# A change to a kernel

A Trainium2 kernel in raw Bass. Each change is traced through the code before it is run; then its result is given, and at the end why.

## The inputs

The reference program's inputs, by name, type and shape:

~~~text
x: float32 [4, 256, 256]
itok_BxS_13_99985: int32 [4, 256]
ctx_2048: float32 [4, 256, 256]
L0_ffn_Wg: float32 [8, 256]
L0_ffn_W1: float32 [8, 176, 256]
L0_ffn_W2: float32 [8, 176, 256]
L0_ffn_W3: float32 [8, 256, 176]
~~~

## The kernel

This version passes the check below.

~~~python
from contextlib import ExitStack
import concourse.bass as bass
from concourse import mybir
from concourse.alu_op_type import AluOpType as ALU
F32 = mybir.dt.float32
F32R = mybir.dt.float32r
I32 = mybir.dt.int32
U32 = mybir.dt.uint32
ACT = mybir.ActivationFunctionType
P = 128
TOKENS, D = 1024, 256
TILES = TOKENS // P
HALF_TILES = TILES // 2
HALF = HALF_TILES * P
KD = D // P
VOCAB, EXPERTS1, FF1 = 12500, 4, 256
EXPERTS2, FF2 = 8, 176
CHUNKS = (EXPERTS1 * FF1 // P, EXPERTS2 * FF2 // P)
ROWS = (P // EXPERTS1, P // EXPERTS2)
UP_COLS = (KD * P, 2 * KD * P)
PIECE = tuple(n + D for n in UP_COLS)
EPS = 1e-5
PER_EXPERT = VOCAB // EXPERTS1
LAG = 3
BUFFERS = 3
DVE_TILES = 2
RING = 5
WARM = 24
STEPS = [(b, h, c) for b in range(2) for h in range(2) for c in range(CHUNKS[b])]
FIRST = {(b, h): STEPS.index((b, h, 0)) for b in range(2) for h in range(2)}
LAST = {(b, h): FIRST[b, h] + CHUNKS[b] - 1 for b in range(2) for h in range(2)}
NSTEPS = len(STEPS)
WAYS = ((0, 1), (1, 0), (1, 1))
WAY_START = {(0, 1): 0, (1, 0): LAST[0, 0] + 1, (1, 1): LAST[0, 1] + 1}
STAGES = {
    "sum": (None, 1, 2),
    "statistics": (None, 2, 3),
    "inverse_deviation": (1, 3, 4),
    "normalise": (4, 3, 4),
    "transpose_tokens": ((7, 0), (6, 0), (6, 1)),
    "tokens_hi": (7, 5, 6),
    "tokens_lo": (6, 4, 6),
    "scores": (None, (7, 0), (7, 0)),
    "score_rows": (None, 7, 7),
    "transpose_scores": (None, (8, 0), (8, 0)),
    "best_two": (None, 7, 8),
    "tanh": (None, 7, 8),
    "softmax": (None, 7, 8),
    "transpose_gates": ((3, 0), (9, 0), (10, 1)),
    "gates_out": (2, 8, 9),
}
FIRST_PIECES = 4
SPLIT_AT = {1: ((0, 4), (0, 5)), 2: ((0, 6),), 3: ((0, 7),)}
SPLIT_AT |= {q: ((1, c),) for c, q in enumerate((6, 8, 10, 14))}
SPLIT_AT |= {FIRST[1, 0] + c - 4: ((1, c),) for c in range(4, CHUNKS[1])}
VECTOR_LO = ((0, 0), (0, 5), (0, 6), (0, 7))
LATE_LO = (1, 3)
ROUTER_STEP = 10
def due(stage, q, slot=None):
    found = []
    for way, at in zip(WAYS, STAGES[stage]):
        if at is not None and at == ((q - WAY_START[way]) if slot is None else (q - WAY_START[way], slot)):
            found.append(way)
    return found
C_IDENT, C_IOTA = 0, P
CONSTS = P + EXPERTS2
def ffn_moe(nc, x, token_ids, weights1, weights2, router, consts, out):
    x_v = x.rearrange("(p t) d -> p t d", t=TILES)
    out_v = out.rearrange("(p t) d -> p t d", t=TILES)
    ctx = ExitStack()
    with ctx:
        def sb(name, shape, dt=F32):
            return ctx.enter_context(nc.sbuf_tensor(name, shape, dt))
        def sem(name):
            return ctx.enter_context(nc.semaphore(name))
        x_sb = sb("x_sb", [P, TILES, D])
        x2_sb = sb("x2_sb", [P, TILES, D])
        norm = sb("norm", [P, HALF_TILES, D])
        out_sb = x_sb
        ids_sb = sb("ids_sb", [P, TILES], I32)
        consts_sb = sb("consts_sb", [P, CONSTS])
        router_raw = sb("router_raw", [P, KD, EXPERTS2])
        router_hl = sb("router_hl", [P, KD, 2, EXPERTS2], F32R)
        raw = sb("raw", [P, RING, PIECE[1]])
        warm_sb = sb("warm_sb", [P, HALF], mybir.dt.bfloat16)
        w_hi = (sb("w_hi1", [P, CHUNKS[0], PIECE[0]], F32R), sb("w_hi2", [P, CHUNKS[1], PIECE[1]], F32R))
        w_lo = (sb("w_lo1", [P, CHUNKS[0], PIECE[0]], F32R), sb("w_lo2", [P, CHUNKS[1], PIECE[1]], F32R))
        hT_hi = sb("hT_hi", [P, 2, KD, HALF], F32R)
        hT_lo = sb("hT_lo", [P, 2, KD, HALF], F32R)
        gate = sb("gate", [P, 2, HALF])
        gate_rows = sb("gate_rows", [P, TILES, P])
        silu = sb("silu", [P, BUFFERS, HALF])
        gated = sb("gated", [P, BUFFERS, HALF])
        act = sb("act", [P, BUFFERS, HALF])
        act_hi = sb("act_hi", [P, BUFFERS, HALF], F32R)
        act_lo = sb("act_lo", [P, BUFFERS, HALF], F32R)
        reached = sb("reached", [P, EXPERTS1 + 1, TILES])
        one_hot = sb("one_hot", [P, EXPERTS1, TILES])
        stats = sb("stats", [P, TILES, 6])
        mv = sb("mv", [P, TILES, 2])
        var = sb("var", [P, TILES])
        rstd = sb("rstd", [P, TILES])
        shift = sb("shift", [P, TILES])
        minus_mean = sb("minus_mean", [P, TILES])
        minus_half = sb("minus_half", [P, TILES])
        score_part = sb("score_part", [P, HALF_TILES, EXPERTS2])
        score = sb("score", [P, HALF_TILES, EXPERTS2])
        top = sb("top", [P, HALF_TILES, 8])
        top_i = sb("top_i", [P, HALF_TILES, 8], U32)
        score_rows = sb("score_rows", [2 * EXPERTS2, HALF])
        gap = sb("gap", [P, HALF_TILES])
        th = sb("th", [P, HALF_TILES])
        prob = sb("prob", [P, 2, HALF_TILES])
        pick = sb("pick", [P, 2, HALF_TILES, EXPERTS2])
        w_tok = sb("w_tok", [P, HALF_TILES, EXPERTS2])
        z = [ctx.enter_context(nc.psum_tensor(f"z{i}", [P, HALF], F32)) for i in range(4)]
        y = [[ctx.enter_context(nc.psum_tensor(f"y{h}{i}", [P, 2 * D], F32)) for i in range(2)] for h in range(2)]
        x_in = [sem(f"x_in{i}") for i in range(TILES // 2)]
        ids_in, consts_in, router_in = sem("ids_in"), sem("consts_in"), sem("router_in")
        w_in = [[sem(f"w_in{b}_{c}") for c in range(CHUNKS[b])] for b in range(2)]
        w_hi_done, w_lo_pool, w_lo_vector = sem("w_hi_done"), sem("w_lo_pool"), sem("w_lo_vector")
        router_hi_done, router_lo_done = sem("router_hi_done"), sem("router_lo_done")
        reached_done, one_hot_done, gate_rows_done = sem("reached_done"), sem("one_hot_done"), sem("gate_rows_done")
        gate_T, gate_done = sem("gate_T"), sem("gate_done")
        var_done, rstd_done = sem("var_done"), sem("rstd_done")
        norm_done, norm_T = sem("norm_done"), sem("norm_T")
        shift_done, norm_act = sem("shift_done"), sem("norm_act")
        hT_hi_done, hT_lo_done = sem("hT_hi_done"), sem("hT_lo_done")
        scored, score_rows_done, scores_T = sem("scored"), sem("score_rows_done"), sem("scores_T")
        gap_done, th_done = sem("gap_done"), sem("th_done")
        up_done, silu_done, gated_done, act_done = sem("up_done"), sem("silu_done"), sem("gated_done"), sem("act_done")
        act_hi_done, act_lo_done = sem("act_hi_done"), sem("act_lo_done")
        down_done, last_tiles, tile_ready = sem("down_done"), sem("last_tiles"), sem("tile_ready")
        warm_in, x2_done, out_ready, stored = sem("warm_in"), sem("x2_done"), sem("out_ready"), sem("stored")
        vector_chain = sem("vector_chain")
        block = ctx.enter_context(nc.Block())
        ident = consts_sb[:, C_IDENT:C_IDENT + P]
        iota = consts_sb[:, C_IOTA:C_IOTA + EXPERTS2]
        def piece_no(b, c):
            return b * CHUNKS[0] + c + 1
        def wait_lo(engine, b, c):
            vector = [p for p in VECTOR_LO if p <= (b, c)]
            if (b, c) in VECTOR_LO:
                engine.wait_ge(w_lo_vector, len(vector))
            else:
                engine.wait_ge(w_lo_pool, piece_no(b, c) - len(vector))
        def raw_piece(b, c):
            return raw[:, (piece_no(b, c) - 1) % RING, 0:PIECE[b]]
        def ln_no(b, h):
            return 2 * b + h
        LN_PARTS = ((0, range(0, 2)), (0, range(2, 4)), (1, range(4, 8)), (2, range(0, 4)), (3, range(4, 8)))
        def ln_part_no(n, t):
            return [i for i, (m, tiles) in enumerate(LN_PARTS) if m == n and t in tiles][0] + 1
        def gate_bank(b, h):
            return y[1][h] if b == 0 else y[h][0]
        def z_banks(q):
            return [z[q % 4]] if STEPS[q][0] == 0 else z[2 * (q % 2):2 * (q % 2) + 2]
        def tiles_of(h):
            return range(h * HALF_TILES, (h + 1) * HALF_TILES)
        @block.sync
        def _(sp):
            def load_piece(b, c):
                if piece_no(b, c) > RING:
                    n = piece_no(b, c) - RING - 1
                    wait_lo(sp, *((0, n) if n < CHUNKS[0] else (1, n - CHUNKS[0])))
                sp.dma_start(raw_piece(b, c), (weights1, weights2)[b][:, c, :]).then_inc(w_in[b][c], 16)
            def load_x(i):
                sp.dma_start(x_sb[:, 2 * i:2 * i + 2, :], x_v[:, 2 * i:2 * i + 2, :]).then_inc(x_in[i], 16)
            load_x(0)
            load_x(1)
            sp.dma_start(consts_sb[:], consts).then_inc(consts_in, 16)
            for c in range(3):
                load_piece(0, c)
            load_x(2)
            load_x(3)
            for c in range(3, CHUNKS[0]):
                load_piece(0, c)
            sp.dma_start(router_raw[:], router).then_inc(router_in, 16)
            for c in range(CHUNKS[1]):
                load_piece(1, c)
            for pair in range(TILES // 4):
                sp.wait_ge(out_ready, pair + 1)
                tiles = slice(2 * pair, 2 * pair + 2)
                sp.dma_start(out_v[:, tiles, :], out_sb[:, tiles, :]).then_inc(stored, 16)
            for i in (0, 2):
                t = HALF_TILES + i
                sp.wait_ge(tile_ready, i + 1)
                sp.dma_start(out_v[:, t, :], out_sb[:, t, :]).then_inc(stored, 16)
            sp.wait_ge(stored, 16 * (TILES // 4 + HALF_TILES))
        @block.gpsimd
        def _(pool):
            def weight_lo(b, c):
                pool.wait_ge(w_hi_done, piece_no(b, c))
                nc.gpsimd.tensor_tensor(w_lo[b][:, c, :], raw_piece(b, c), w_hi[b][:, c, :].bitcast(F32),
                                        ALU.subtract).then_inc(w_lo_pool, 1)
            def inverse_deviation(b, h):
                for part, (n, tiles) in enumerate(LN_PARTS):
                    if n == ln_no(b, h):
                        pool.wait_ge(var_done, part + 1)
                        cols = slice(tiles.start, tiles.stop)
                        nc.gpsimd.tensor_tensor(rstd[:, cols], var[:, cols], minus_half[:, cols], ALU.pow)\
                            .then_inc(rstd_done, 1)
            def scaled_mean(b, h):
                pool.wait_ge(rstd_done, ln_part_no(ln_no(b, h), h * HALF_TILES))
                cols = slice(h * HALF_TILES + DVE_TILES, (h + 1) * HALF_TILES)
                nc.gpsimd.tensor_tensor(shift[:, cols], minus_mean[:, cols], rstd[:, cols], ALU.mult).then_inc(shift_done, 1)
            nc.gpsimd.memset(minus_half[:], -0.5).then_inc(reached_done, 1)
            nc.gpsimd.memset(reached[:, 0, :], 1.0).then_inc(reached_done, 1)
            nc.gpsimd.memset(reached[:, EXPERTS1, :], 0.0).then_inc(reached_done, 1)
            pool.wait_ge(ids_in, 16)
            for e in range(1, EXPERTS1):
                nc.gpsimd.tensor_scalar(reached[:, e, :], ids_sb[:], float(e * PER_EXPERT), None, ALU.is_ge)\
                    .then_inc(reached_done, 1)
            pool.wait_ge(reached_done, EXPERTS1 + 2)
            nc.gpsimd.tensor_tensor(one_hot[:], reached[:, 0:EXPERTS1, :], reached[:, 1:, :], ALU.subtract)\
                .then_inc(one_hot_done, 1)
            inverse_deviation(0, 0)
            pool.wait_ge(w_lo_vector, 1)
            for c in range(FIRST_PIECES):
                if (0, c) not in VECTOR_LO:
                    weight_lo(0, c)
            for q, (b, h, c) in enumerate(STEPS):
                if b == 0:
                    pool.wait_ge(silu_done, q + 1)
                    if q >= BUFFERS:
                        pool.wait_ge(act_done, q - BUFFERS + 1)
                    if c == 0:
                        pool.wait_ge(gate_done, ln_no(b, h) + 1)
                    nc.gpsimd.tensor_tensor(gated[:, q % BUFFERS, :], silu[:, q % BUFFERS, :], gate[:, h, :], ALU.mult)\
                        .then_inc(gated_done, 1)
                for bb, hh in due("inverse_deviation", q):
                    inverse_deviation(bb, hh)
                    scaled_mean(bb, hh)
                if LATE_LO in SPLIT_AT.get(q - 1, ()):
                    weight_lo(*LATE_LO)
                for piece in SPLIT_AT.get(q, ()):
                    if piece not in VECTOR_LO and piece != LATE_LO:
                        weight_lo(*piece)
        @block.scalar
        def _(act_e):
            def weight_hi(b, c):
                act_e.wait_ge(w_in[b][c], 16)
                nc.scalar.copy(w_hi[b][:, c, :], raw_piece(b, c)).then_inc(w_hi_done, 1)
            def tokens_hi(b, h):
                for k in range(KD):
                    act_e.wait_ge(norm_T, KD * ln_no(b, h) + k + 1)
                    if b == 1 and k == 0:
                        act_e.wait_ge(up_done, LAST[0, h] + 1)
                    nc.scalar.copy(hT_hi[:, h, k, :], y[h][k][:]).then_inc(hT_hi_done, 1)
            def normalise_rest(b, h, src):
                act_e.wait_ge(shift_done, ln_no(b, h))
                act_e.wait_ge(rstd_done, ln_part_no(ln_no(b, h), h * HALF_TILES))
                act_e.wait_ge(norm_T, KD * ln_no(b, h))
                for i in range(DVE_TILES, HALF_TILES):
                    t = h * HALF_TILES + i
                    nc.scalar.activation(norm[:, i, :], src[:, t, :], ACT.Identity, bias=shift[:, t:t + 1],
                                         scale=rstd[:, t:t + 1]).then_inc(norm_act, 1)
            def gates_out(b, h):
                act_e.wait_ge(gate_T, ln_no(b, h) + 1)
                if b == 1:
                    act_e.wait_ge(gated_done, LAST[0, h] + 1)
                nc.scalar.copy(gate[:, h, :], gate_bank(b, h)[:]).then_inc(gate_done, 1)
            def round_act(q):
                act_e.wait_ge(act_done, q + 1)
                if q >= BUFFERS:
                    act_e.wait_ge(down_done, q - BUFFERS + 1)
                nc.scalar.copy(act_hi[:, q % BUFFERS, :], act[:, q % BUFFERS, :]).then_inc(act_hi_done, 1)
            def spread_gates(h):
                t0 = h * HALF_TILES
                rows = gate_rows[:, t0:t0 + HALF_TILES, :].rearrange("p t (e r) -> p t e r", r=ROWS[0])
                picks = one_hot[:, :, t0:t0 + HALF_TILES].rearrange("p e t -> p t e").unsqueeze(3)
                nc.scalar.copy(rows, picks.to_broadcast([P, HALF_TILES, EXPERTS1, ROWS[0]]))\
                    .then_inc(gate_rows_done, 1)
            act_e.dma_start(ids_sb[:], token_ids).then_inc(ids_in, 16)
            nc.scalar.preload_act_table(ACT.Silu)
            weight_hi(0, 0)
            act_e.wait_ge(one_hot_done, 1)
            spread_gates(0)
            weight_hi(0, 1)
            weight_hi(0, 2)
            tokens_hi(0, 0)
            weight_hi(0, 3)
            gates_out(0, 0)
            spread_gates(1)
            for q, (b, h, c) in enumerate(STEPS):
                act_e.wait_ge(up_done, q + 1)
                if q >= BUFFERS:
                    act_e.wait_ge(act_done, q - BUFFERS + 1)
                nc.scalar.activation(silu[:, q % BUFFERS, :], z_banks(q)[0][:], ACT.Silu).then_inc(silu_done, 1)
                first_tokens = [way for way in due("tokens_hi", q) if way != (1, 1)]
                for way in first_tokens:
                    tokens_hi(*way)
                if q >= 1:
                    round_act(q - 1)
                if q == ROUTER_STEP:
                    act_e.wait_ge(router_in, 16)
                    nc.scalar.copy(router_hl[:, :, 0, :], router_raw[:]).then_inc(router_hi_done, 1)
                if not first_tokens:
                    for way in due("tokens_hi", q):
                        tokens_hi(*way)
                for _, hh in due("score_rows", q):
                    act_e.wait_ge(scored, hh + 1)
                    nc.scalar.copy(score_rows[:], y[hh][0][0:2 * EXPERTS2, :]).then_inc(score_rows_done, 1)
                for _, hh in due("tanh", q):
                    act_e.wait_ge(gap_done, hh + 1)
                    nc.scalar.activation(th[:], gap[:], ACT.Tanh, scale=0.5).then_inc(th_done, 1)
                for way in due("gates_out", q):
                    gates_out(*way)
                for piece in SPLIT_AT.get(q, ()):
                    weight_hi(*piece)
                for bb, hh in due("normalise", q):
                    normalise_rest(bb, hh, (x_sb, x2_sb)[bb])
            round_act(NSTEPS - 1)
            for i in (1, 3):
                t = HALF_TILES + i
                act_e.wait_ge(tile_ready, i + 1)
                act_e.dma_start(out_v[:, t, :], out_sb[:, t, :]).then_inc(stored, 16)
        @block.vector
        def _(dve):
            chain = [0]
            def link(ins):
                chain[0] += 1
                ins.then_inc(vector_chain, 1)
                dve.wait_ge(vector_chain, chain[0])
            def statistics(b, h, src):
                for n, tiles in LN_PARTS:
                    if n == ln_no(b, h):
                        for t in tiles:
                            if b == 0 and t % 2 == 0:
                                dve.wait_ge(x_in[t // 2], 16)
                            last = nc.vector.bn_stats(stats[:, t, :], src[:, t, :])
                        link(last)
                        for t in tiles:
                            last = nc.vector.bn_aggr(mv[:, t, :], stats[:, t, :])
                        link(last)
                        cols = slice(tiles.start, tiles.stop)
                        if ln_no(b, h):
                            nc.vector.tensor_scalar(minus_mean[:, cols], mv[:, cols, 0], -1.0, None, ALU.mult)
                        nc.vector.tensor_scalar(var[:, cols], mv[:, cols, 1], EPS, None, ALU.add).then_inc(var_done, 1)
            def normalise(b, h, src):
                if ln_no(b, h):
                    dve.wait_ge(norm_T, KD * ln_no(b, h))
                for i, t in list(enumerate(tiles_of(h)))[:DVE_TILES if ln_no(b, h) else HALF_TILES]:
                    dve.wait_ge(rstd_done, ln_part_no(ln_no(b, h), t))
                    nc.vector.tensor_scalar(norm[:, i, :], src[:, t, :], mv[:, t, 0:1], rstd[:, t:t + 1],
                                            ALU.subtract, ALU.mult).then_inc(norm_done, 1)
            def tokens_lo(b, h):
                for k in range(KD):
                    dve.wait_ge(hT_hi_done, KD * ln_no(b, h) + k + 1)
                    nc.vector.tensor_tensor(hT_lo[:, h, k, :], y[h][k][:], hT_hi[:, h, k, :].bitcast(F32),
                                            ALU.subtract).then_inc(hT_lo_done, 1)
            def add_bank(h, i, src, dst, done):
                t = h * HALF_TILES + 2 * i
                nc.vector.tensor_tensor(dst[:, t:t + 2, :].rearrange("p t d -> p (t d)"), y[h][i][:],
                                        src[:, t:t + 2, :].rearrange("p t d -> p (t d)"), ALU.add).then_inc(done, 1)
            def add_block(b, h, src, dst, done):
                dve.wait_ge(down_done, LAST[b, h] + 1)
                for i in range(2):
                    add_bank(h, i, src, dst, done)
            def best_two(h):
                dve.wait_ge(scores_T, h + 1)
                sc = y[h][1][:, 0:HALF_TILES * 2 * EXPERTS2].rearrange("p (t a e) -> p t a e", a=2, e=EXPERTS2)
                link(nc.vector.tensor_copy(score_part[:], sc[:, :, 1, :]))
                link(nc.vector.tensor_tensor(score[:], sc[:, :, 0, :], score_part[:], ALU.add))
                for i in range(HALF_TILES):
                    last = nc.vector.max(top[:, i, :], score[:, i, :])
                link(last)
                for i in range(HALF_TILES):
                    last = nc.vector.max_index(top_i[:, i, :], top[:, i, :], score[:, i, :])
                link(last)
                nc.vector.tensor_tensor(gap[:], top[:, :, 1], top[:, :, 0], ALU.subtract).then_inc(gap_done, 1)
                for j in range(2):
                    last = nc.vector.tensor_tensor(
                        pick[:, j, :, :], iota.unsqueeze(1).to_broadcast([P, HALF_TILES, EXPERTS2]),
                        top_i[:, :, j:j + 1].to_broadcast([P, HALF_TILES, EXPERTS2]), ALU.is_equal)
                link(last)
            def softmax_gates(h):
                dve.wait_ge(th_done, h + 1)
                for j, s in enumerate((-0.5, 0.5)):
                    last = nc.vector.tensor_scalar(prob[:, j, :], th[:], s, 0.5, ALU.mult, ALU.add)
                link(last)
                for j in range(2):
                    last = nc.vector.tensor_tensor(
                        pick[:, j, :, :], pick[:, j, :, :],
                        prob[:, j, :].unsqueeze(2).to_broadcast([P, HALF_TILES, EXPERTS2]), ALU.mult)
                link(last)
                link(nc.vector.tensor_tensor(w_tok[:], pick[:, 0, :, :], pick[:, 1, :, :], ALU.add))
                for i, t in enumerate(tiles_of(h)):
                    nc.vector.tensor_copy(gate_rows[:, t, :].rearrange("p (e r) -> p e r", r=ROWS[1]),
                                          w_tok[:, i, :].unsqueeze(2).to_broadcast([P, EXPERTS2, ROWS[1]]))\
                        .then_inc(gate_rows_done, 1)
            def act_low(q):
                dve.wait_ge(act_hi_done, q + 1)
                if q >= BUFFERS:
                    dve.wait_ge(down_done, q - BUFFERS + 1)
                i = q % BUFFERS
                nc.vector.tensor_tensor(act_lo[:, i, :], act[:, i, :], act_hi[:, i, :].bitcast(F32), ALU.subtract)\
                    .then_inc(act_lo_done, 1)
            def weight_lo(b, c):
                dve.wait_ge(w_hi_done, piece_no(b, c))
                nc.vector.tensor_tensor(w_lo[b][:, c, :], raw_piece(b, c), w_hi[b][:, c, :].bitcast(F32),
                                        ALU.subtract).then_inc(w_lo_vector, 1)
            nc.vector.memset(warm_sb[:], 0.0).then_inc(warm_in, 1)
            statistics(0, 0, x_sb)
            normalise(0, 0, x_sb)
            for c in range(FIRST_PIECES):
                if (0, c) in VECTOR_LO:
                    weight_lo(0, c)
            tokens_lo(0, 0)
            statistics(0, 1, x_sb)
            for q, (b, h, c) in enumerate(STEPS):
                i = q % BUFFERS
                if b == 1:
                    dve.wait_ge(up_done, q + 1)
                    if c == 0:
                        dve.wait_ge(gate_done, ln_no(b, h) + 1)
                    nc.vector.tensor_tensor(gated[:, i, :], gate[:, h, :], z_banks(q)[1][:], ALU.mult)\
                        .then_inc(gated_done, 1)
                if q >= 1:
                    act_low(q - 1)
                dve.wait_ge(gated_done, q + 1)
                if b == 1:
                    dve.wait_ge(silu_done, q + 1)
                factor = z_banks(q)[0][:] if b == 0 else silu[:, i, :]
                nc.vector.tensor_tensor(act[:, i, :], gated[:, i, :], factor, ALU.mult).then_inc(act_done, 1)
                for piece in SPLIT_AT.get(q, ()):
                    if piece in VECTOR_LO:
                        weight_lo(*piece)
                if q == ROUTER_STEP:
                    dve.wait_ge(router_hi_done, 1)
                    nc.vector.tensor_tensor(router_hl[:, :, 1, :], router_raw[:], router_hl[:, :, 0, :].bitcast(F32),
                                            ALU.subtract).then_inc(router_lo_done, 1)
                for _, hh in due("sum", q):
                    add_block(0, hh, x_sb, x2_sb, x2_done)
                for _, hh in due("statistics", q):
                    dve.wait_ge(x2_done, 2 * hh + 2)
                    statistics(1, hh, x2_sb)
                for bb, hh in due("normalise", q):
                    normalise(bb, hh, (x_sb, x2_sb)[bb])
                for way in due("tokens_lo", q):
                    tokens_lo(*way)
                for _, hh in due("best_two", q):
                    best_two(hh)
                for _, hh in due("softmax", q):
                    softmax_gates(hh)
                if q == LAST[1, 0] + LAG + 1:
                    add_block(1, 0, x2_sb, out_sb, out_ready)
            act_low(NSTEPS - 1)
            for i in range(HALF_TILES):
                t = HALF_TILES + i
                dve.wait_ge(last_tiles, 2 * (i // 2) + 2)
                nc.vector.tensor_tensor(out_sb[:, t, :], y[1][i // 2][:, (i % 2) * D:(i % 2 + 1) * D], x2_sb[:, t, :],
                                        ALU.add).then_inc(tile_ready, 1)
        @block.tensor
        def _(pe):
            def transpose_gates(b, h, bank):
                for i, t in enumerate(tiles_of(h)):
                    pe.wait_ge(gate_rows_done, h + 1 if b == 0 else 2 + t + 1)
                    last = nc.tensor.transpose(bank[:, i * P:(i + 1) * P], gate_rows[:, t, :], ident)
                last.then_inc(gate_T, 1)
            def transpose_tokens(b, h):
                for k in range(KD):
                    for i in range(HALF_TILES):
                        n = ln_no(b, h)
                        if n == 0:
                            pe.wait_ge(norm_done, i + 1)
                        elif i < DVE_TILES:
                            pe.wait_ge(norm_done, HALF_TILES + DVE_TILES * (n - 1) + i + 1)
                        else:
                            pe.wait_ge(norm_act, (HALF_TILES - DVE_TILES) * (n - 1) + i - DVE_TILES + 1)
                        last = nc.tensor.transpose(y[h][k][:, i * P:(i + 1) * P], norm[:, i, k * P:(k + 1) * P], ident)
                    last.then_inc(norm_T, 1)
            def route_scores(h):
                pe.wait_ge(hT_hi_done, KD * ln_no(1, h) + KD)
                pe.wait_ge(router_lo_done, 1)
                pe.wait_ge(hT_lo_done, KD * ln_no(1, h) + 1)
                for k in range(KD):
                    nc.tensor.matmul(y[h][0][0:2 * EXPERTS2, :], router_hl[:, k, :, :].rearrange("p a e -> p (a e)"),
                                     hT_hi[:, h, k, :], start=(k == 0), stop=False, skip_group_check=True)
                pe.wait_ge(hT_lo_done, KD * ln_no(1, h) + KD)
                for k in range(KD):
                    last = nc.tensor.matmul(y[h][0][0:EXPERTS2, :], router_hl[:, k, 0, :], hT_lo[:, h, k, :],
                                            start=False, stop=(k == KD - 1), skip_group_check=True)
                last.then_inc(scored, 1)
            def transpose_scores(h):
                pe.wait_ge(score_rows_done, h + 1)
                for i in range(HALF_TILES):
                    last = nc.tensor.transpose(y[h][1][:, i * 2 * EXPERTS2:(i + 1) * 2 * EXPERTS2],
                                               score_rows[:, i * P:(i + 1) * P], ident[0:2 * EXPERTS2, 0:2 * EXPERTS2])
                last.then_inc(scores_T, 1)
            def up(q):
                b, h, c = STEPS[q]
                wait_lo(pe, b, c)
                if q >= len(z) and b == 0:
                    pe.wait_ge(act_done, q - len(z) + 1)
                elif b == 1 and q < FIRST[1, 0] + 2:
                    pe.wait_ge(act_done, 2 * q - FIRST[1, 0] - 2)
                elif b == 1:
                    pe.wait_ge(silu_done, q - 1)
                    pe.wait_ge(gated_done, q - 1)
                for m, bank in enumerate(z_banks(q)):
                    def product(w, tokens, k, **flags):
                        cols = slice((m * KD + k) * P, (m * KD + k + 1) * P)
                        return nc.tensor.matmul(bank[:], w[b][:, c, cols], tokens[:, h, k, :], **flags)
                    for k in range(KD):
                        if c == 0 and m == 0:
                            pe.wait_ge(hT_hi_done, KD * ln_no(b, h) + k + 1)
                        product(w_hi, hT_hi, k, start=(k == 0), stop=False)
                        product(w_lo, hT_hi, k, start=False, stop=False)
                    for k in range(KD):
                        if c == 0 and m == 0:
                            pe.wait_ge(hT_lo_done, KD * ln_no(b, h) + k + 1)
                        last = product(w_hi, hT_lo, k, start=False, stop=(k == KD - 1))
                last.then_inc(up_done, 1)
            def down(q):
                b, h, c = STEPS[q]
                pe.wait_ge(act_lo_done, q + 1)
                wd = slice(UP_COLS[b], PIECE[b])
                for i in range(HALF_TILES):
                    rows = slice(i * P, (i + 1) * P)
                    o = y[h][i // 2][:, (i % 2) * D:(i % 2 + 1) * D]
                    first = c == 0 and i % 2 == 0
                    for j, (a, w) in enumerate(((act_lo, w_hi), (act_hi, w_lo), (act_hi, w_hi))):
                        last = nc.tensor.matmul(o, a[:, q % BUFFERS, rows], w[b][:, c, wd], start=(first and j == 0),
                                                stop=(c == CHUNKS[b] - 1 and j == 2), skip_group_check=True)
                    if q == NSTEPS - 1:
                        last.then_inc(last_tiles, 1)
                if q < NSTEPS - 1:
                    last.then_inc(down_done, 1)
            def warm():
                for _ in range(WARM):
                    nc.tensor.matmul(z[3][:], warm_sb[:, 0:P], warm_sb[:], start=True, stop=True)
            def stages(q, slot):
                for way in due("transpose_gates", q, slot):
                    transpose_gates(*way, gate_bank(*way))
                for bb, hh in due("transpose_tokens", q, slot):
                    if bb == 0:
                        pe.wait_ge(gate_done, 2)
                    else:
                        pe.wait_ge(x2_done, 2 * hh + 2)
                    transpose_tokens(bb, hh)
                for _, hh in due("scores", q, slot):
                    route_scores(hh)
                for _, hh in due("transpose_scores", q, slot):
                    transpose_scores(hh)
            pe.wait_ge(warm_in, 1)
            warm()
            pe.wait_ge(consts_in, 16)
            transpose_gates(0, 0, gate_bank(0, 0))
            transpose_tokens(0, 0)
            for q in range(NSTEPS + LAG):
                if q < NSTEPS:
                    up(q)
                stages(q, 0)
                if q >= LAG:
                    b, h, c = STEPS[q - LAG]
                    if c == 0:
                        if b == 0:
                            pe.wait_ge(hT_lo_done, KD * ln_no(0, h) + KD)
                        else:
                            pe.wait_ge(gate_done, ln_no(1, h) + 1)
                    down(q - LAG)
                stages(q, 1)
def kernel(x, itok_BxS_13_99985, ctx_2048, L0_ffn_Wg, L0_ffn_W1, L0_ffn_W2, L0_ffn_W3):
    import numpy as np
    import concourse.bacc as bacc
    from concourse.bass_utils import run_bass_kernel_spmd
    c1, c2 = CHUNKS
    ctx = np.asarray(ctx_2048)
    up1 = ctx.reshape(EXPERTS1, c1, ROWS[0], KD, P).transpose(4, 1, 3, 0, 2).reshape(P, c1, KD * P)
    down1 = ctx.reshape(EXPERTS1, D, c1, ROWS[0]).transpose(0, 3, 2, 1).reshape(P, c1, D)
    ups2 = [np.asarray(w).reshape(EXPERTS2, c2, ROWS[1], KD, P).transpose(4, 1, 3, 0, 2).reshape(P, c2, KD * P)
            for w in (L0_ffn_W1, L0_ffn_W2)]
    down2 = np.asarray(L0_ffn_W3).reshape(EXPERTS2, D, c2, ROWS[1]).transpose(0, 3, 2, 1).reshape(P, c2, D)
    consts = np.zeros((P, CONSTS), np.float32)
    consts[:, C_IDENT:C_IDENT + P] = np.eye(P)
    consts[:, C_IOTA:] = np.arange(EXPERTS2)
    arrays = {
        "x_dram": np.ascontiguousarray(np.asarray(x).reshape(TOKENS, D)),
        "token_ids_dram": np.ascontiguousarray(np.asarray(itok_BxS_13_99985).reshape(P, TILES)),
        "weights1_dram": np.ascontiguousarray(np.concatenate([up1, down1], axis=2)),
        "weights2_dram": np.ascontiguousarray(np.concatenate([*ups2, down2], axis=2)),
        "router_dram": np.ascontiguousarray(np.asarray(L0_ffn_Wg).reshape(EXPERTS2, KD, P).transpose(2, 1, 0)),
        "consts_dram": consts,
    }
    nc = bacc.Bacc("TRN2", target_bir_lowering=False, num_devices=1)
    ins = [nc.dram_tensor(n, a.shape, mybir.dt.from_np(a.dtype), kind="ExternalInput").ap() for n, a in arrays.items()]
    out = nc.dram_tensor("out_dram", (TOKENS, D), F32, kind="ExternalOutput").ap()
    ffn_moe(nc, *ins, out)
    r = run_bass_kernel_spmd(nc, [arrays], core_ids=[0])
    return r.results[0]["out_dram"].reshape(np.asarray(x).shape)
~~~

## The check

Each version is built for the chip and then run in the instruction-level simulator with its race detector on. The run must end, and the outputs must be finite and agree with the reference within bounds. A version can fail by a data race, a semaphore race, a deadlock, NaN or inf, wrong values, a read of memory that it has not written, or a refusal by the build. The simulator fills memory that was never written with NaN and refuses most reads of bytes that still belong to an earlier tile. The race detector takes semaphore waits and drains, with what follows from them, as order. Queue order serves between TensorE's matmuls and transposes, except in the row-tile case below; on another engine it does not order a compute instruction's write after an earlier compute instruction's read, whatever the distance. It also counts as data races, when nothing orders them, two engines on one PSUM bank and 32-partition quadrant, reads included; two matmuls from different row tiles of one tiling mode into one bank and quadrant; and two Pool instructions in which different Q7 cores both read or both write the same 16 partitions, the cores being counted from each operand's start partition. A wait on an engine's compute instruction covers its earlier compute instructions. Most reads of SBUF or PSUM bytes last written under another tensor's name are refused, padding included.

## Change 1, to the kernel above

~~~diff
--- before.py
+++ after.py
@@ -35,12 +35,12 @@
 STAGES = {
     "sum": (None, 1, 2),
     "statistics": (None, 2, 3),
-    "inverse_deviation": (1, 3, 4),
+    "inverse_deviation": (2, 3, 4),
     "normalise": (4, 3, 4),
     "transpose_tokens": ((7, 0), (6, 0), (6, 1)),
     "tokens_hi": (7, 5, 6),
     "tokens_lo": (6, 4, 6),
-    "scores": (None, (7, 0), (7, 0)),
+    "scores": (None, (7, 0), (7, 1)),
     "score_rows": (None, 7, 7),
     "transpose_scores": (None, (8, 0), (8, 0)),
     "best_two": (None, 7, 8),
@@ -155,6 +155,8 @@
             return y[1][h] if b == 0 else y[h][0]
         def z_banks(q):
             return [z[q % 4]] if STEPS[q][0] == 0 else z[2 * (q % 2):2 * (q % 2) + 2]
+        def act_place(q):
+            return z_banks(q)[0][:] if STEPS[q][0] == 0 else act[:, q % BUFFERS, :]
         def tiles_of(h):
             return range(h * HALF_TILES, (h + 1) * HALF_TILES)
         @block.sync
@@ -264,7 +266,7 @@
                 act_e.wait_ge(act_done, q + 1)
                 if q >= BUFFERS:
                     act_e.wait_ge(down_done, q - BUFFERS + 1)
-                nc.scalar.copy(act_hi[:, q % BUFFERS, :], act[:, q % BUFFERS, :]).then_inc(act_hi_done, 1)
+                nc.scalar.copy(act_hi[:, q % BUFFERS, :], act_place(q)).then_inc(act_hi_done, 1)
             def spread_gates(h):
                 t0 = h * HALF_TILES
                 rows = gate_rows[:, t0:t0 + HALF_TILES, :].rearrange("p t (e r) -> p t e r", r=ROWS[0])
@@ -394,7 +396,7 @@
                 if q >= BUFFERS:
                     dve.wait_ge(down_done, q - BUFFERS + 1)
                 i = q % BUFFERS
-                nc.vector.tensor_tensor(act_lo[:, i, :], act[:, i, :], act_hi[:, i, :].bitcast(F32), ALU.subtract)\
+                nc.vector.tensor_tensor(act_lo[:, i, :], act_place(q), act_hi[:, i, :].bitcast(F32), ALU.subtract)\
                     .then_inc(act_lo_done, 1)
             def weight_lo(b, c):
                 dve.wait_ge(w_hi_done, piece_no(b, c))
@@ -410,19 +412,21 @@
             statistics(0, 1, x_sb)
             for q, (b, h, c) in enumerate(STEPS):
                 i = q % BUFFERS
+                if q == FIRST[1, 0]:
+                    act_low(q - 1)
                 if b == 1:
                     dve.wait_ge(up_done, q + 1)
                     if c == 0:
                         dve.wait_ge(gate_done, ln_no(b, h) + 1)
-                    nc.vector.tensor_tensor(gated[:, i, :], gate[:, h, :], z_banks(q)[1][:], ALU.mult)\
+                    nc.vector.tensor_tensor(z_banks(q)[1][:], gate[:, h, :], z_banks(q)[1][:], ALU.mult)\
                         .then_inc(gated_done, 1)
-                if q >= 1:
+                if q >= 1 and q != FIRST[1, 0]:
                     act_low(q - 1)
                 dve.wait_ge(gated_done, q + 1)
                 if b == 1:
                     dve.wait_ge(silu_done, q + 1)
-                factor = z_banks(q)[0][:] if b == 0 else silu[:, i, :]
-                nc.vector.tensor_tensor(act[:, i, :], gated[:, i, :], factor, ALU.mult).then_inc(act_done, 1)
+                factors = (gated[:, i, :], z_banks(q)[0][:]) if b == 0 else (z_banks(q)[1][:], silu[:, i, :])
+                nc.vector.tensor_tensor(act_place(q), *factors, ALU.mult).then_inc(act_done, 1)
                 for piece in SPLIT_AT.get(q, ()):
                     if piece in VECTOR_LO:
                         weight_lo(*piece)
@@ -492,12 +496,11 @@
                 b, h, c = STEPS[q]
                 wait_lo(pe, b, c)
                 if q >= len(z) and b == 0:
-                    pe.wait_ge(act_done, q - len(z) + 1)
+                    pe.wait_ge(act_lo_done, q - len(z) + 1)
                 elif b == 1 and q < FIRST[1, 0] + 2:
-                    pe.wait_ge(act_done, 2 * q - FIRST[1, 0] - 2)
+                    pe.wait_ge(act_lo_done, 2 * q - FIRST[1, 0] - 2)
                 elif b == 1:
-                    pe.wait_ge(silu_done, q - 1)
-                    pe.wait_ge(gated_done, q - 1)
+                    pe.wait_ge(act_done, q - 1)
                 for m, bank in enumerate(z_banks(q)):
                     def product(w, tokens, k, **flags):
                         cols = slice((m * KD + k) * P, (m * KD + k + 1) * P)
~~~

### Trace

1. The diff in order:
 - `inverse_deviation` for way (0,1) moves from Pool step 1 to 2 (`rstd`, `shift`, `rstd_done`, `shift_done`).
 - `scores` for (1,1) moves from (23, slot 0) to (23, slot 1), after `down(20)` (bank `y[1][0]`, `scored`).
 - `act_place`: block 0 puts `act` into PSUM bank `z[q % 4]`; block 1 keeps SBUF `act`.
 - `round_act` and `act_low` read `act_place(q)`.
 - The DVE loop runs `act_low(15)` first at q=16. Block 1 `gated` goes in place into `z_banks(q)[1]`. `act` takes new factors and destination.
 - `up` waits: block 0 and q=16, 17 use `act_lo_done`; later steps use `act_done >= q-1` in place of `silu_done` and `gated_done`.

2. Constants: CHUNKS are (8, 11), NSTEPS is 38, FIRST is 0, 8, 16, 27 and LAST is 7, 15, 26, 37. WAY_START is 0, 8, 16.

3. Does the later Pool inverse starve anyone? `var_done` 3 comes from `statistics(0, 1)`, before the DVE loop. Pool at q=2 needs only `silu_done` 3. The consumers are DVE `normalise` at q=4 (`rstd_done` 3) and ACT `normalise_rest` at q=4 (`shift_done` 1). Pool's gated(3) needs `act_done` 1 and nothing from step 4. Pool still issues the LN parts in order 1 to 5, so every threshold keeps its meaning. `minus_mean` is written before the `var` instruction, whose increment Pool waits on. No cycle here.

4. Operand legality. Block 0 act reads `gated` (SBUF) and z (PSUM) and writes z in fp32. Block 1 gated reads `gate` (SBUF) and z[1]; act reads z[1] and `silu` (SBUF). `act_low` reads z and `act_hi` (SBUF). Each has at most one PSUM tensor input, the Trainium skill's PSUM limit for VectorE, and writes to PSUM are 4-byte. Pool's gated remains SBUF only. In-place operands coincide exactly, with no partial overlap.

5. Block 0 bank life, q=0 on z[0]. PE raises `up_done` 1; ACT silu reads z[0] and raises `silu_done` 1; Pool gated waits on that and raises `gated_done` 1; DVE waits `gated_done >= q + 1` and overwrites z[0], raising `act_done` 1. ACT `round_act(0)` waits `act_done` 1 and raises `act_hi_done` 1; DVE `act_low(0)` waits for that and raises `act_lo_done` 1. PE up(4) waits `act_lo_done >= 1`. Could ACT still be reading when PE restarts the bank? The chain through `act_hi_done` closes it. The bank has one user at a time.

6. Handover. up(16) uses z[0], z[1], last used by 12 and 13; it waits 2*16-18=14, so act_low(13) is done. up(17) uses z[2], z[3], last used by 14 and 15, and waits 16, so act_low(15) is done. Is there a deadlock, since DVE at q=16 waits `gate_done` 3, ACT's `gates_out` at q=16 waits `gate_T` 3, and PE transposes those gates at (17,0), after up(17)? The new `if q == FIRST[1, 0]: act_low(q - 1)` stands before those DVE waits. It needs `act_hi_done` 16, from ACT's `round_act(15)` at q=16, which precedes `gates_out`; that needs `up_done` 17, where up(16) asks only `act_lo_done` 14 (DVE q=14). It also needs `down_done` 13, and down(12) runs at PE q=15. So up(17) can run, then the transposes, then the gates. The second call is skipped by `q != FIRST[1, 0]`, so counts stay one per step.

7. Block 1 banks. up(18) waits `act_done` 17, thus act(16). Does that cover ACT's silu(16) read of z[0] and the in-place write to z[1]? DVE waits `silu_done >= 17` and `gated_done >= 17` before act(16), and act(16) is the last reader of z[1]. Middle: up(26) waits 25, act(24). Last: up(37) waits 36, act(35), on the same bank pair. Both removed waits are implied. While DVE writes z[1] of a step, ACT reads z[0] of it: separate full-bank tensors, so no collision.

8. SBUF `act` slots. act(16), act(17), act(18) are the first writes under that name, and only steps with b=1 read it, after `act_done`. act(19) overwrites slot 1: ACT's read of 16 is covered by `act_hi_done` 17, awaited in act_low(16); DVE's own read by the wait on `gated_done` 20, whose instruction follows act_low(16). Block 1 no longer writes SBUF `gated`, and nothing in block 1 reads it.

9. Tighter waits against the forward-looking stalls:
 - DVE q=6 `tokens_lo` needs ACT q=7 and PE (7,0); up(7) wants `act_lo_done` 4 and DVE has issued 6. It also needs `gate_done` 2, from ACT q=2 with PE (3,0), where up(3) has no such wait.
 - DVE q=9 sum wants down(7) at PE q=10; up(10) wants 7, down(7) wants 8, and 9 are available.
 - DVE q=12 `tokens_lo` needs PE (14,0); up(14) wants 11, and 12 are available.
 - DVE q=15 `best_two` needs PE (16,0); up(16) wants 14, down(12) wants 13, and 15 are available.
 - DVE q=18 sum needs down(15) at PE q=18: `act_lo_done` 16, present.
 - ACT q=25 `gates_out` needs PE (26,1): up(26) wants `act_done` 25, and down(23) wants `act_lo_done` 24, both from DVE q=24.
 None of these waits returns to its waiter.

10. Scores at (23,1). ACT q=23 waits `scored` 2 after `round_act(22)`. PE reaches it through down(20), needing `act_lo_done` 21 from DVE q=21. Then (24,0) follows up(24), needing `act_done` 23 from DVE q=22. `route_scores` waits `hT_lo_done` 7 before writing `y[1][0]`, after ACT and DVE left that bank; down(20) writes `y[0]`. `transpose_scores` stays after it.

11. Semaphores: `act_lo_done` comes from DVE alone, in order. `gated_done` changes from Pool to DVE after 16, and DVE already waited for 16 at act(15), so each threshold has one meaning. DVE writes leave the written bits alone, and each `up` starts with `start=(k == 0)`, so the in-place product cannot leak into the next sum.

12. Forecast: no fault found. The riskiest new access is PE restarting a z bank that now holds `act`, with the q=16 handover beside it; the `act_lo_done` waits and the early `act_low(q - 1)` close both. A pass is expected.

Verdict before the run: it passes the check (chance of passing: 90 in 100).

### Result

The version passed the check. It also gave the right result on a Trainium2 chip.

## Why change 1 passed

A near version deadlocked:

~~~text
DeadlockException: Deadlock detected!
simulate(): machine quiescent with 50 timeline(s) still parked — deadlock:
  core 0 I-1416: parked on SemWait { wait: SyncWait { sync_type: semaphore, id: 154, ant_name: Some("act_lo_done"), wait_mode: sem_ge_imm, wait_value: Some(16), wait_reg: None }, receive_overhead_ns: 29 }
  core 0 I-1438: parked on Dev
~~~

From that version to this one:

~~~diff
--- before.py
+++ after.py
@@ -413,4 +413,6 @@
             for q, (b, h, c) in enumerate(STEPS):
                 i = q % BUFFERS
+                if q == FIRST[1, 0]:
+                    act_low(q - 1)
                 if b == 1:
                     dve.wait_ge(up_done, q + 1)
@@ -419,5 +421,5 @@
                     nc.vector.tensor_tensor(z_banks(q)[1][:], gate[:, h, :], z_banks(q)[1][:], ALU.mult)\
                         .then_inc(gated_done, 1)
-                if q >= 1:
+                if q >= 1 and q != FIRST[1, 0]:
                     act_low(q - 1)
                 dve.wait_ge(gated_done, q + 1)
~~~

The tightest place is the handover at q=16. `up(17)` reuses z[2] and z[3], which now hold the act values of steps 14 and 15, so its wait `pe.wait_ge(act_lo_done, 2 * q - FIRST[1, 0] - 2)` asks for 16, which only `act_low(15)` supplies.

TensorE transposes the gates of (1, 0) at step 17, slot 0, after `up(17)`. ACT's `gates_out` needs that transpose, and VectorE at q=16 waits `gate_done` 3. In this version the early call under `if q == FIRST[1, 0]:` issues `act_low(15)` before that wait. It needs `act_hi_done` 16, which ACT's `round_act(15)` gives ahead of `gates_out`.

The near version kept `act_low(q - 1)` after the gate wait. The cycle is then `up(17)`, transposes, `gate_done` 3, `act_low(15)`, `up(17)`. Its message shows I-1416 parked on `act_lo_done` at 16; the code waits for that value only in `up(17)` and, later on the same engine, in `down(15)`, so this is TensorE at `up(17)`. The second parked entry is cut off.

The kernel before the change waited `act_done` 16 there, from act(15) at q=15, ahead of the gate wait. The deciding rule, that each engine meets its waits in program order, comes from the code. The second hunk keeps `act_low(15)` to one call.

The trace in hindsight. The forecast was right. Step 6 decided it: it found that `up(17)` waits for 16 ahead of the gate transposes and that the early `act_low(q - 1)` stands before the gate wait. The near version's message agrees with the value 16.



The pass also settles for the checker the doubts on z bank reuse in steps 5 and 7, the in-place gated product in step 4, and the moved scores in step 10. The stated chip result supports the same on hardware. No step rested on left-out lines.

To carry over. When a bank-reuse wait is moved to a later stage of the consumer, check whether that stage is issued behind a wait that itself depends on the engine now held, above all at the handover between two blocks.
